# A change to a kernel

A Trainium2 kernel in raw Bass. Each change is traced through the code before it is run; then its result is given, and at the end why.

## The inputs

From the reference program:

~~~python
kernel_name = 'mk_hybrid_d1_jaxref_r8_e00b52'
~~~

The reference program's inputs, by name, type and shape:

~~~text
L0_attn_a_x: float32 [8, 512, 128]
L0_attn_a_w_qkv: float32 [3072, 128]
L0_attn_a_w_fproj: float32 [64, 32]
L0_attn_a_b_fproj: float32 [64]
L0_attn_a_w_out: float32 [128, 1024]
L0_attn_a_b_out: float32 [128]
L0_attn_b_wq: float32 [128, 128]
L0_attn_b_bq: float32 [128]
L0_attn_b_wk: float32 [128, 128]
L0_attn_b_bk: float32 [128]
L0_attn_b_wv: float32 [128, 128]
L0_attn_b_bv: float32 [128]
L0_attn_b_wo: float32 [128, 128]
L0_attn_b_bo: float32 [128]
L0_ffn_w1: float32 [512, 128]
L0_ffn_b1: float32 [512]
L0_ffn_w2: float32 [128, 512]
L0_ffn_b2: float32 [128]
~~~

## The kernel

This version passes the check below. Parts that the changes do not touch are left out, as marked.

~~~python
from contextlib import ExitStack
import numpy as np
import concourse.bass as bass
from concourse import mybir
F32 = mybir.dt.float32
F16 = mybir.dt.float16
BF16 = mybir.dt.bfloat16
ALU = mybir.AluOpType
ACT = mybir.ActivationFunctionType
AX = mybir.AxisListType
P = 128
BATCH, SEQ, DIM = 8, 512, 128
TOKENS = BATCH * SEQ
TILES = TOKENS // P
BLOCK = 512
TPB = BLOCK // P
BLOCKS = TOKENS // BLOCK
EPS = 1e-5
WSCALE = 64.0
# ... lines 20 to 26 left out
B_HEADS, B_HEAD, CHUNK = 16, 8, 128
CHUNKS = SEQ // CHUNK
B_GROUPS = B_HEADS // 4
B_SCALE = float(B_HEAD) ** -0.5
HIDDEN = 512
HT = HIDDEN // P
def at_least(eng, sem, value):
    if not isinstance(value, int) or value > 0:
        eng.wait_ge(sem, value)
class Space:
    def __init__(self, nc, ctx, tag):
        self.nc, self.ctx, self.tag = nc, ctx, tag
    def sb(self, name, shape, dt):
        return self.ctx.enter_context(self.nc.sbuf_tensor(f"{self.tag}_{name}", shape, dt))
    def ps(self, name, shape):
        return self.ctx.enter_context(self.nc.psum_tensor(f"{self.tag}_{name}", shape, F32))
    def sem(self, name):
        return self.ctx.enter_context(self.nc.semaphore(f"{self.tag}_{name}"))
class Norm:
    def __init__(self, s, ident, minus_half, bank):
        self.ident, self.minus_half, self.bank = ident, minus_half, bank
# ... lines 48 to 58 left out
        self.normed_ready = s.sem("normed_ready")
        self.turned = s.sem("turned")
        self.hi_ready = s.sem("xt_hi_ready")
        self.xt_ready = s.sem("xt_ready")
# ... lines 63 to 79 left out
    def pool_rstd(self, pool, n):
        pool.wait_ge(self.moments_ready, n + 1)
        pool.tensor_tensor(self.rstd[:], self.var_eps[:], self.minus_half[:, 0:TPB],
                           ALU.pow).then_inc(self.rstd_ready, 1)
    def dve_apply(self, dve, n, x4):
        dve.wait_ge(self.rstd_ready, n + 1)
        for t in range(TPB):
            dve.tensor_scalar(self.normed[:, t, :], x4[:, t, :], self.mean[:, t:t + 1], self.rstd[:, t:t + 1],
                              ALU.subtract, ALU.mult).then_inc(self.normed_ready, 1)
    def pe_turn(self, pe, n):
        pe.wait_ge(self.normed_ready, TPB * n + TPB)
        for t in range(TPB):
            last = pe.transpose(self.bank[:, t * P:(t + 1) * P], self.normed[:, t, :], self.ident[:])
        last.then_inc(self.turned, 1)
    def act_hi(self, act, n, hi):
        act.wait_ge(self.turned, n + 1)
        act.activation(hi, self.bank[:], ACT.Copy).then_inc(self.hi_ready, 1)
    def dve_lo(self, dve, n, hi, lo):
        dve.wait_ge(self.hi_ready, n + 1)
        dve.tensor_tensor(lo, self.bank[:], hi, ALU.subtract).then_inc(self.xt_ready, 1)
# ... lines 100 to 103 left out
def prepare(nc, d, x_all, ident, minus_half, wa, wf, wb):
    SLICE = KINDS * A_INNER // BLOCKS
# ... lines 106 to 122 left out
        turn_bank = s.ps("turn_bank", [P, BLOCK])
        four_bank = s.ps("four_bank", [P, SEQ])
        alpha_bank = s.ps("alpha_bank", [P, SEQ])
        norm = Norm(s, ident, minus_half, turn_bank)
# ... lines 127 to 138 left out
        bias_added = s.sem("bias_added")
# ... lines 140 to 150 left out
        block = ctx.enter_context(nc.Block())
# ... lines 152 to 170 left out
            def x_block(n):
                return x_all[:, bass.ds(n * TPB, TPB), :]
# ... lines 173 to 195 left out
            dve.tensor_reduce(wf["alpha1"][:], w1_raw[:], AX.X, ALU.add,
                              apply_absolute_value=True).then_inc(alpha1_sum, 1)
            dve.wait_ge(masks_ready, 4)
            dve.scalar_tensor_tensor(out=wf["sign1"][:], in0=w1t_raw[:], scalar=0.0, in1=below[:, 0, :],
                                     op0=ALU.is_gt, op1=ALU.subtract).then_inc(done, 1)
# ... lines 201 to 204 left out
            dve.tensor_scalar(wf["alpha1"][:], wf["alpha1"][:], 1.0 / DIM, None, ALU.mult).then_inc(done, 1)
# ... lines 206 to 216 left out
            dve.tensor_tensor(wf["w2"][:], alpha_bank[:, 0:DIM].unsqueeze(1).to_broadcast([P, HT, DIM]), wf["w2"][:],
                              ALU.mult).then_inc(done, 1)
        @block.gpsimd
        def _(pool):
            def add_bias(n):
                pool.wait_ge(norm.normed_ready, TPB * n + TPB)
                x4 = x_all[:, bass.ds(n * TPB, TPB), :]
                pool.tensor_tensor(x4, x4, b_out[:].unsqueeze(1).to_broadcast([P, TPB, DIM]),
                                   ALU.add).then_inc(bias_added, 1)
# ... lines 226 to 267 left out
def attention_a(nc, x_all, ident, wa):
    xt_hi, xt_lo, w_hi, w_lo, wo, cos, sin, four = (
        wa[k] for k in ("xt_hi", "xt_lo", "w_hi", "w_lo", "wo", "cos", "sin", "four"))
    STEPS = BATCH * A_PAIRS
    UNITS = SEQ // P
    HQ = 2
    HEADCOLS = A_HEAD + 1
    with ExitStack() as ctx:
# ... lines 276 to 284 left out
        unit = s.sb("unit", [P, P], BF16)
        neg_max = s.sb("neg_max", [P, UNITS, HQ], BF16)
# ... lines 287 to 291 left out
        scores = s.ps("scores", [P, HQ, SEQ])
        turned = s.ps("turned", [P, 2, HQ, TPB, P])
        pv = s.ps("pv", [P, 2 * HQ, P])
# ... lines 295 to 306 left out
        scores_ready = s.sem("scores_ready")
# ... lines 308 to 310 left out
        exp_ready = s.sem("exp_ready")
# ... lines 312 to 322 left out
            def __init__(self, number, residue, batch):
                self.number, self.residue, self.batch = number, residue, batch
            def ahead(self, by):
                at = self.residue + by
                return Step(self.number + by, at % A_PAIRS, self.batch + at // A_PAIRS)
# ... lines 328 to 344 left out
        def run(eng, step):
            for n in range(-2, STEPS + 2):
                step(Step(n, n % A_PAIRS, n // A_PAIRS))
# ... lines 348 to 357 left out
        block = ctx.enter_context(nc.Block())
# ... lines 359 to 609 left out
        def _(dve):
# ... lines 611 to 617 left out
            def maxima(g, u):
                n = 4 * g.number + u
                dve.wait_ge(scores_ready, n + 1)
                if not g.first():
                    dve.wait_ge(turned_ready, n - 3)
                dve.tensor_reduce(neg_max[:, u, :], scores[:], AX.X, ALU.max, negate=True).then_inc(max_ready, 1)
# ... lines 624 to 630 left out
            def normalise(g, half):
                n = 2 * g.number + half
                dve.wait_ge(pv_ready, 2 * n + 2)
                dve.reciprocal(inv_sum[:], pv[:, :, A_HEAD]).then_inc(inv_ready, 1)
# ... lines 635 to 639 left out
            def add_out(g):
                dve.wait_ge(sum_ready, g.quad() + 1)
                x4 = x_all[:, bass.ds(g.batch * TPB, TPB), :].rearrange("p t c -> p (t c)")
                dve.tensor_tensor(x4, side[:], x4, ALU.add).then_inc(x_added, 1)
            def step(g):
                last, nxt, later = g.ahead(-1), g.ahead(1), g.ahead(2)
                if g.at(-2):
                    dve.memset(v_hi[:], 1.0).then_inc(ones_set, 1)
                    dve.tensor_copy(unit[:], ident[:]).then_inc(unit_set, 1)
# ... lines 649 to 663 left out
                if nxt.there():
                    maxima(nxt, 0)
                if g.there():
                    probs_lo(g, 2)
                if nxt.there():
                    maxima(nxt, 1)
                if last.there() and last.residue % 4 == 3:
                    add_out(last)
# ... lines 672 to 807 stand in the diff
    HQ = 2
    ROWS = 32
    INTER = B_HEADS * CHUNKS
# ... lines 811 to 816 stand in the diff
        apart = s.sb("apart", [P, TPB], F32)
        squares = s.sb("squares", [P, TPB], F32)
        var_eps = s.sb("var_eps", [P, TPB], F32)
        rstd = s.sb("rstd", [P, TPB], F32)
        shift = s.sb("shift", [P, TPB], F32)
        normed = s.sb("normed", [P, TPB, DIM], F32)
        xt_hi = s.sb("xt_hi", [P, SEQ], F16)
        xt_lo = s.sb("xt_lo", [P, SEQ], F16)
# ... lines 825 to 828 left out
        q_stack = s.sb("q_stack", [P, 2, B_GROUPS, SEQ], F16)
        k_stack = s.sb("k_stack", [P, 2, B_GROUPS, SEQ], F16)
        v_dense = s.sb("v_dense", [P, CHUNKS, DIM], F32)
        v_cols = s.sb("v_cols", [P, 2, CHUNKS, B_HEADS, ROWS], F32)
# ... lines 833 to 841 left out
        vmo_hi = s.sb("vmo_hi", [P, 2, DIM], F16)
        vmo_lo = s.sb("vmo_lo", [P, 2, DIM], F16)
        causal = s.sb("causal", [P, CHUNKS, B_HEADS, CHUNKS], BF16)
        unit = s.sb("unit", [P, P], BF16)
        one_rows = s.sb("one_rows", [P, SEQ], F16)
        mean_col = s.sb("mean_col", [P, 1], F32)
        v_scale = s.sb("v_scale", [P, 1], F32)
# ... lines 849 to 853 left out
        inter_probs = s.sb("inter_probs", [P, CHUNKS + 1, INTER], F32)
        at_hi = s.sb("at_hi", [P, 2, SEQ], F16)
        at_lo = s.sb("at_lo", [P, 2, SEQ], F16)
        neg_max = s.sb("neg_max", [P, 2, UH], BF16)
        probs_t = s.sb("probs_t", [P, 2, HQ, B_GROUPS, CHUNK], F32)
        heads_t = s.sb("heads_t", [P, 2, 4, CHUNK], F32)
        inv_sum = s.sb("inv_sum", [P, B_GROUPS, 4], F32)
# ... lines 861 to 870 stand in the diff
        vm_out = small[0:INTER, 128:128 + DIM]
        tables_set = s.sem("tables_set")
        stacks_zero = s.sem("stacks_zero")
        columns_zero = s.sem("columns_zero")
        rows_zero = s.sem("rows_zero")
        columns_set = s.sem("columns_set")
# ... lines 877 to 881 left out
        normed_ready = s.sem("normed_ready")
        xt_ready = s.sem("xt_ready")
# ... lines 884 to 915 left out
        scores_ready = s.sem("scores_ready")
        max_ready = s.sem("max_ready")
        turned_ready = s.sem("turned_ready")
        exp_ready = s.sem("exp_ready")
        pv_ready = s.sem("pv_ready")
        pv_copied = s.sem("pv_copied")
        back_ready = s.sem("back_ready")
        inv_ready = s.sem("inv_ready")
        back_taken = s.sem("back_taken")
        ot_ready = s.sem("ot_ready")
        ot_hi_ready = s.sem("ot_hi_ready")
        ot_split = s.sem("ot_split")
        op_ready = s.sem("op_ready")
        out_added = s.sem("out_added")
        def is_last(b, steps=1):
# ... lines 931 to 941 stand in the diff
            return x_all[:, bass.ds(n * TPB, TPB), :]
        def chunk(c):
            return slice(c * CHUNK, (c + 1) * CHUNK)
        def unit_heads(u):
            return [2 * (u % 2) + i for i in range(HQ)]
        block = ctx.enter_context(nc.Block())
        @block.tensor
        def _(pe):
            def turn_x(n):
                pe.wait_ge(normed_ready, TPB * n + TPB)
                at_least(pe, at_split, n)
                for t in range(TPB):
                    mm = pe.transpose(side[:, chunk(t)], normed[:, t, :], ident[:])
                mm.then_inc(xt_ready, 1)
# ... lines 956 to 959 left out
            def project_k(n):
                pe.wait_ge(xt_split, n + 1)
                project(1, k_ready)
            def project_q(n):
                pe.wait_ge(k_summed, n + 1)
                project(0, q_ready)
            def project_v(n):
# ... lines 967 to 973 left out
                mm.then_inc(v_ready, 1)
# ... lines 975 to 981 left out
            def means_out(n):
                pe.wait_ge(vm_own, 2 * n + 2)
                three_products(pe, vm_out, vm_own_hi[:].rearrange("p h c -> p (h c)"),
                               vm_own_lo[:].rearrange("p h c -> p (h c)"), w["o_hi"][:],
                               w["o_lo"][:]).then_inc(vmo_ready, 1)
# ... lines 987 to 1008 left out
            def stacks_ready(b):
                pe.wait_ge(k_stacked, MOVES * b + MOVES)
                pe.wait_ge(q_stacked, MOVES * b + MOVES)
            def score(par, u, i, g):
                c, r = u // 2, unit_heads(u)[i]
                rows = slice(ROWS * r, ROWS * r + ROWS)
                return pe.matmul(scores[:, i, g, :], q_stack[rows, par, g, chunk(c)], k_stack[rows, par, g, chunk(c)],
                                 start=True, stop=True)
# ... lines 1017 to 1021 left out
            def both_scores(b, par, u):
# ... lines 1023 to 1033 left out
                for g in range(B_GROUPS):
                    for i in range(HQ):
                        mm = turned_score(par, u, i, g)
                    if g == B_GROUPS - 1:
                        mm.then_inc(turned_ready, 1)
                    if more:
                        for i in range(HQ):
                            mm = score(next_par, next_u, i, g)
                        if g == B_GROUPS - 1:
                            mm.then_inc(scores_ready, 1)
            def values(b, par, u):
# ... lines 1045 to 1047 left out
                pe.wait_ge(exp_ready, UNITS * b + u + 1)
                if u % 2 == 0:
                    at_least(pe, pv_copied, CHUNKS * b + c)
                for i, r in enumerate(unit_heads(u)):
                    for g in range(B_GROUPS):
                        mm = pe.matmul(pv[ROWS * g:ROWS * g + ROWS, r, :], v_cols[:, par, c, 4 * g + r, :],
                                       probs_t[:, u % 2, i, g, :], start=True, stop=True)
# ... lines 1055 to 1060 stand in the diff
                mm.then_inc(back_ready, 1)
            def turn_out(p, par):
                pe.wait_ge(back_taken, CHUNKS * p + CHUNKS)
                if is_last(p, 2):
                    pe.wait_ge(at_split, SEQS)
                    pe.wait_ge(out_added, p)
                else:
                    pe.wait_ge(q_split, p + 3)
                for c in range(CHUNKS):
                    mm = pe.transpose(side[:, chunk(c)], heads_out[:, par, c, :], ident[:])
                mm.then_inc(ot_ready, 1)
            def project_out(p, par):
# ... lines 1073 to 1077 left out
                for c in range(CHUNKS):
# ... lines 1079 to 1082 left out
                    mm = three_products(pe, to, ot_hi[:, chunk(c)], ot_lo[:, chunk(c)], w["o_hi"][:], w["o_lo"][:],
                                        first=False)
                mm.then_inc(op_ready, 1)
            def step(b, par):
                nxt, n, p = 1 - par, b + 1, b - 1
                for u in range(UNITS):
# ... lines 1089 to 1110 left out
                    elif not is_first(b):
                        values(p, nxt, UNITS - 1)
                    if u == 1 and not is_first(b):
                        turn_back(p, 3)
                    if u % 2 == 1 and u > 1:
# ... lines 1116 to 1144 stand in the diff
                act.wait_ge(shift_ready, n + 1)
                at_least(act, xt_ready, n)
                x4 = x_block(n)
                for t in range(TPB):
                    act.activation(normed[:, t, :], x4[:, t, :], ACT.Identity, bias=shift[:, t:t + 1],
                                   scale=rstd[:, t:t + 1]).then_inc(normed_ready, 1)
            def x_hi(n):
                act.wait_ge(xt_ready, n + 1)
                at_least(act, v_ready, n)
                act.activation(xt_hi[:], side[:], ACT.Copy).then_inc(xt_hi_ready, 1)
            def key_hi(n):
                act.wait_ge(k_ready, n + 1)
                at_least(act, k_stacked, MOVES * n)
                act.activation(k_hi[:], side[:], ACT.Copy, scale=1.0 / WSCALE).then_inc(k_hi_ready, 1)
            def query_hi(n):
                act.wait_ge(q_ready, n + 1)
                at_least(act, q_stacked, MOVES * n)
                at_least(act, si_ready, n)
                act.activation(q_hi[:], side[:], ACT.Copy, scale=Q_SCALE).then_inc(q_hi_ready, 1)
            def move_query(n, par, g):
                rows = B_HEAD * 4
                act.wait_ge(q_hi_ready, n + 1)
                at_least(act, turned_ready, UNITS * (n - 1))
                for c in (0, 1):
                    act.dma_start(q_stack[c:P:4, par, g, :], q_hi[g * rows:(g + 1) * rows, :]).then_inc(q_stacked, 16)
            def value_dense(n):
                act.wait_ge(v_ready, n + 1)
                at_least(act, v_columns, n)
                at_least(act, vm_ready, n)
                act.activation(v_dense[:].rearrange("p c f -> p (c f)"), side[:],
                               ACT.Copy).then_inc(v_copied, 1)
            def inter_exps(n):
                act.wait_ge(si_taken, n + 1)
                at_least(act, inter_probs_ready, n)
                act.activation(inter_exp[:], inter[:], ACT.Exp).then_inc(inter_exp_ready, 1)
            def means_hi(n, par):
                act.wait_ge(vmo_ready, n + 1)
                at_least(act, op_ready, n - 1)
                act.activation(vmo_hi[0:INTER, par, :], vm_out, ACT.Copy).then_inc(vmo_hi_ready, 1)
            def inter_hi(n, par):
                act.wait_ge(at_ready, n + 1)
                at_least(act, op_ready, n - 1)
                act.activation(at_hi[:, par, :], side[:], ACT.Copy).then_inc(at_hi_ready, 1)
# ... lines 1188 to 1198 stand in the diff
                act.activation(ot_hi[:], side[:], ACT.Copy).then_inc(ot_hi_ready, 1)
            def step(b, par):
                nxt, n, p = 1 - par, b + 1, b - 1
                for u in range(UNITS):
                    exps(b, u)
                    if not is_last(b):
# ... lines 1205 to 1216 left out
                        if u == 7:
                            means_hi(n, nxt)
                            inter_hi(n, nxt)
                    if u == 3 and not is_first(b):
                        out_hi(p)
                    if u == 0 and not is_first(b):
                        copy_heads(p, 3)
                    if u % 2 == 0 and u > 0:
# ... lines 1225 to 1248 stand in the diff
                rows = B_HEAD * 4
                for g in range(B_GROUPS):
                    for c in copies:
                        sp.dma_start(to[c:P:4, par, g, :], src[g * rows:(g + 1) * rows, :]).then_inc(done, 16)
            def stack(n, par):
                at_least(sp, turned_ready, UNITS * (n - 1))
                sp.wait_ge(k_hi_ready, n + 1)
                move(k_stack, par, (0, 2), k_hi, k_stacked)
                sp.wait_ge(k_split, n + 1)
                move(k_stack, par, (1,), k_lo, k_stacked)
                sp.wait_ge(q_split, n + 1)
                move(q_stack, par, (2,), q_lo, q_stacked)
# ... lines 1261 to 1266 stand in the diff
                pool.wait_ge(moments_ready, n + 1)
                at_least(pool, normed_ready, TPB * n)
                pool.tensor_tensor(rstd[:], var_eps[:], minus_half[:, 0:TPB], ALU.pow).then_inc(rstd_ready, 1)
                pool.wait_ge(rstd_ready, n + 1)
                pool.tensor_tensor(shift[:], neg_mean[:], rstd[:], ALU.mult).then_inc(shift_ready, 1)
# ... lines 1272 to 1278 left out
            def key_means(n):
                own(n, km_hi, km_lo, km_own_hi, km_own_lo, km_split, si_ready, km_own)
            def value_means(n):
                own(n, vm_hi, vm_lo, vm_own_hi, vm_own_lo, vm_split, vmo_ready, vm_own)
            def value_columns(n, par):
# ... lines 1284 to 1289 left out
            def inter_normalise(n):
# ... lines 1291 to 1296 left out
            def step(b, par):
                n = b + 1
                if not is_last(b):
                    key_means(n)
                    if not is_last(b, 2):
                        row_scale(b + 2)
# ... lines 1303 to 1318 stand in the diff
                half = DIM // 2
                x4 = x_block(n)
                at_least(dve, shift_ready, n)
                for t in range(TPB):
                    dve.bn_stats(stats[:, t, :], x4[:, t, :]).then_inc(stats_ready, 1)
                dve.wait_ge(stats_ready, TPB * n + TPB)
                dve.tensor_tensor(neg_mean[:], stats[:, :, 1], stats[:, :, 4], ALU.add).then_inc(moment_steps, 1)
                dve.tensor_tensor(apart[:], stats[:, :, 1], stats[:, :, 4], ALU.subtract).then_inc(moment_steps, 1)
                dve.tensor_tensor(squares[:], stats[:, :, 2], stats[:, :, 5], ALU.add).then_inc(moment_steps, 1)
# ... lines 1328 to 1332 left out
                dve.tensor_tensor(squares[:], squares[:], apart[:], ALU.add).then_inc(moment_steps, 1)
                dve.wait_ge(moment_steps, 6 * n + 6)
                dve.tensor_scalar(var_eps[:], squares[:], 1.0 / DIM, EPS, ALU.mult, ALU.add).then_inc(moments_ready, 1)
            def x_lo(n):
                dve.wait_ge(xt_hi_ready, n + 1)
                dve.tensor_tensor(xt_lo[:], side[:], xt_hi[:], ALU.subtract).then_inc(xt_split, 1)
            def key_lo(n):
# ... lines 1340 to 1342 left out
                dve.tensor_reduce(km_sum[:], side[:].rearrange("p (c t) -> p c t", c=CHUNKS), AX.X,
                                  ALU.add).then_inc(k_summed, 1)
            def key_means(n):
                dve.wait_ge(k_summed, n + 1)
                at_least(dve, km_own, 2 * n)
                dve.tensor_scalar(km_hi[:], km_sum[:], 1.0 / (WSCALE * CHUNK), None, ALU.mult).then_inc(km_split, 1)
# ... lines 1349 to 1351 left out
            def query_lo(n):
                dve.wait_ge(q_hi_ready, n + 1)
                dve.scalar_tensor_tensor(out=q_lo[:], in0=side[:], scalar=Q_SCALE, in1=q_hi[:], op0=ALU.mult,
                                         op1=ALU.subtract).then_inc(q_split, 1)
            def inter_shift(n):
# ... lines 1357 to 1359 left out
                dve.tensor_reduce(inter_max[:], quads(side[:, 0:CHUNKS * INTER]), AX.X, ALU.max).then_inc(si_max, 1)
# ... lines 1361 to 1364 left out
            def inter_sums(n):
                dve.wait_ge(inter_exp_ready, n + 1)
                dve.tensor_reduce(inter_sum[:], inter_exp[:].rearrange("p (i j) -> p i j", j=CHUNKS), AX.X,
                                  ALU.add).then_inc(inter_summed, 1)
# ... lines 1369 to 1371 left out
            def value_means(n):
# ... lines 1373 to 1377 left out
            def means_lo(n, par):
                dve.wait_ge(vmo_hi_ready, n + 1)
                dve.tensor_tensor(vmo_lo[0:INTER, par, :], vm_out, vmo_hi[0:INTER, par, :], ALU.subtract).then_inc(vmo_split, 1)
            def inter_lo(n, par):
                dve.wait_ge(at_hi_ready, n + 1)
                dve.tensor_tensor(at_lo[:, par, :], side[:], at_hi[:, par, :],
                                  ALU.subtract).then_inc(at_split, 1)
# ... lines 1385 to 1391 stand in the diff
                dve.reciprocal(inv_sum[:], back[:, :, :, B_HEAD].rearrange("p r g -> p g r")).then_inc(inv_ready, 1)
                dve.wait_ge(inv_ready, CHUNKS * b + c + 1)
                dve.tensor_tensor(heads_out[:, par, c, :].rearrange("p (g r e) -> p g r e", g=B_GROUPS, r=4),
                                  back[:, :, :, 0:B_HEAD].rearrange("p r g e -> p g r e"),
                                  inv_sum[:].unsqueeze(3).to_broadcast([P, B_GROUPS, 4, B_HEAD]),
                                  ALU.mult).then_inc(back_taken, 1)
# ... lines 1398 to 1400 left out
            def add_out(p):
                dve.wait_ge(op_ready, p + 1)
                x4 = x_block(p)
                dve.scalar_tensor_tensor(out=x4, in0=side[:].rearrange("p (t f) -> p t f", t=TPB),
                                         scalar=1.0 / WSCALE, in1=x4, op0=ALU.mult, op1=ALU.add).then_inc(out_added, 1)
            def step(b, par):
                nxt, n, p = 1 - par, b + 1, b - 1
                for u in range(UNITS):
# ... lines 1409 to 1430 left out
                    if u == 3 and not is_first(b):
                        out_lo(p)
                    if u == 5 and not is_last(b):
                        value_means(n)
                    if u == 6 and not is_first(b):
                        add_out(p)
# ... lines 1437 to 1475 stand in the diff
        x_all = s.sb("x_all", [P, TILES, DIM], F32)
        ident = s.sb("ident", [P, P], F32)
        minus_half = s.sb("minus_half", [P, TPB], F32)
        wf = {"sign1": s.sb("sign1", [P, HIDDEN], F16), "w2": s.sb("w2", [P, HT, DIM], F32),
              "alpha1": s.sb("alpha1", [P, HT], F32),
              "b1": s.sb("b1", [P, HT], F32), "b2": s.sb("b2", [P, DIM], F32)}
        wb = {f"{k}_{half}": s.sb(f"{k}_{half}", [P, DIM], F16) for k in "qkvo" for half in ("hi", "lo")}
        wb["bias_rows"] = s.sb("bias_rows", [P, 4, DIM], F16)
        wb["own_rows"] = s.sb("own_rows", [P, B_HEADS], F16)
        with ExitStack() as keep:
            a = Space(nc, keep, "aw")
            wa = {"xt_hi": a.sb("xt_hi", [P, TOKENS], F16), "xt_lo": a.sb("xt_lo", [P, TOKENS], F16),
                  "w_hi": a.sb("w_hi", [P, KINDS, A_INNER], F16), "w_lo": a.sb("w_lo", [P, KINDS, A_INNER], F16),
                  "wo": a.sb("wo", [P, A_PAIRS, DIM], F32),
                  "cos": a.sb("cos", [P, 2, SEQ], F32), "sin": a.sb("sin", [P, 2, SEQ], F32),
# ... lines 1491 to 1499 stand in the diff
    d["x"] = f["attn_a_x"].reshape(TILES, P, DIM).transpose(1, 0, 2)
    wq, wk, wv = f["attn_a_w_qkv"].reshape(3, A_HEADS, A_HEAD, DIM)
    kinds = [wq, wk, wv]
    d["w_a"] = np.stack([w.reshape(A_INNER, DIM).T for w in kinds], axis=1)
# ... lines 1504 to 1519 left out
    w1, w2 = f["ffn_w1"], f["ffn_w2"]
# ... lines 1521 to 1543 left out
~~~

## The check

Each version is built for the chip and then run in the instruction-level simulator with its race detector on. The run must end, and the outputs must be finite and agree with the reference within bounds. A version can fail by a data race, a semaphore race, a deadlock, NaN or inf, wrong values, a read of memory that it has not written, or a refusal by the build. The simulator fills memory that was never written with NaN and refuses most reads of bytes that still belong to an earlier tile. The race detector takes semaphore waits and drains, with what follows from them, as order. Queue order serves between TensorE's matmuls and transposes, except in the row-tile case below; on another engine it does not order a compute instruction's write after an earlier compute instruction's read, whatever the distance. It also counts as data races, when nothing orders them, two engines on one PSUM bank and 32-partition quadrant, reads included; two matmuls from different row tiles of one tiling mode into one bank and quadrant; and two Pool instructions in which different Q7 cores both read or both write the same 16 partitions, the cores being counted from each operand's start partition. A wait on an engine's compute instruction covers its earlier compute instructions. Most reads of SBUF or PSUM bytes last written under another tensor's name are refused, padding included.

## Change 1, to the kernel above

~~~diff
--- before.py
+++ after.py
@@ -672,136 +672,107 @@
                 if g.there():
                     normalise(g, 0)
             run(dve, step)
-def feed_forward(nc, x_all, ident, minus_half, w, tag, out=None):
-    with ExitStack() as ctx:
+class FeedForward:
+    def __init__(self, nc, ctx, x_all, ident, minus_half, w, tag, banks):
         s = Space(nc, ctx, tag)
-        xt_hi = s.sb("xt_hi", [P, 2, BLOCK], F16)
-        xt_lo = s.sb("xt_lo", [P, 2, BLOCK], F16)
-        hidden = s.sb("hidden", [P, 2, HT, BLOCK], F32)
-        turn_bank = s.ps("turn_bank", [P, BLOCK])
-        up = s.ps("up", [P, HT, BLOCK])
-        down = s.ps("down", [P, TPB, DIM])
-        norm = Norm(s, ident, minus_half, turn_bank)
-        up_ready = s.sem("up_ready")
-        gelu_ready = s.sem("gelu_ready")
-        down_ready = s.sem("down_ready")
-        bias_added = s.sem("bias_added")
-        summed = s.sem("summed")
-        def x_block(n):
-            if isinstance(n, int):
-                return x_all[:, n * TPB:(n + 1) * TPB, :]
-            return x_all[:, bass.ds(n * TPB, TPB), :]
-        def steps(eng, step):
-            with eng.Fori(0, BLOCKS // 2 - 2) as i:
-                step(2 * i, 0)
-                step(2 * i + 1, 1)
-            for n in range(BLOCKS - 4, BLOCKS):
-                step(n, n % 2)
-        def has(n):
-            return not isinstance(n, int) or n < BLOCKS
-        stored = s.sem("stored")
-        block = ctx.enter_context(nc.Block())
-        if out is not None:
-            @block.sync
-            def _(sp):
-                with sp.Fori(0, BLOCKS) as n:
-                    at = bass.ds(n * TPB, TPB)
-                    sp.wait_ge(summed, n + 2)
-                    sp.dma_start(out[:, at, :], x_all[:, at, :]).then_inc(stored, 16)
-                sp.wait_ge(stored, 16 * BLOCKS)
-        @block.tensor
-        def _(pe):
-            def expand(n, par):
-                pe.wait_ge(norm.xt_ready, n + 1)
-                for j in range(HT):
-                    if not (isinstance(n, int) and n == 0):
-                        pe.wait_ge(gelu_ready, HT * n - HT + j + 1)
-                    hid = slice(j * P, (j + 1) * P)
-                    pe.matmul(up[:, j, :], w["sign1"][:, hid], xt_hi[:, par, :], start=True, stop=False)
-                    pe.matmul(up[:, j, :], w["sign1"][:, hid], xt_lo[:, par, :], start=False,
-                              stop=True).then_inc(up_ready, 1)
-            def contract(n, par):
-                pe.wait_ge(gelu_ready, HT * n + HT)
-                pe.wait_ge(summed, n + 1)
-                for t in range(TPB):
-                    tok = slice(t * P, (t + 1) * P)
-                    for j in range(HT):
-                        mm = pe.matmul(down[:, t, :], hidden[:, par, j, tok], w["w2"][:, j, :], start=(j == 0),
-                                       stop=(j == HT - 1))
-                mm.then_inc(down_ready, 1)
-            def step(n, par):
-                if has(n + 1):
-                    expand(n + 1, 1 - par)
-                if has(n + 2):
-                    norm.pe_turn(pe, n + 2)
-                contract(n, par)
-            pe.sem_inc(down_ready, 1)
-            norm.pe_turn(pe, 0)
-            expand(0, 0)
-            norm.pe_turn(pe, 1)
-            steps(pe, step)
-        @block.scalar
-        def _(act):
-            def gelu(n, par, j):
-                act.wait_ge(up_ready, HT * n + j + 1)
-                act.activation(hidden[:, par, j, :], up[:, j, :], ACT.Gelu, bias=w["b1"][:, j:j + 1],
-                               scale=w["alpha1"][:, j:j + 1]).then_inc(gelu_ready, 1)
-            def activate(n, par):
-                at_least(act, down_ready, n)
-                for j in range(HT):
-                    gelu(n, par, j)
-            def step(n, par):
-                if has(n + 1):
-                    activate(n + 1, 1 - par)
-                if has(n + 2):
-                    norm.act_hi(act, n + 2, xt_hi[:, par, :])
-            norm.act_hi(act, 0, xt_hi[:, 0, :])
-            norm.act_hi(act, 1, xt_hi[:, 1, :])
-            activate(0, 0)
-            steps(act, step)
-        @block.gpsimd
-        def _(pool):
-            def add_bias(n):
-                pool.wait_ge(norm.normed_ready, TPB * n + TPB)
-                x4 = x_block(n)
-                pool.tensor_tensor(x4, x4, w["b2"][:].unsqueeze(1).to_broadcast([P, TPB, DIM]),
-                                   ALU.add).then_inc(bias_added, 1)
-            def step(n, par):
-                if has(n + 3):
-                    add_bias(n + 3)
-                if has(n + 4):
-                    norm.pool_rstd(pool, n + 4)
-            for n in range(4):
-                norm.pool_rstd(pool, n)
-                if n < 3:
-                    add_bias(n)
-            steps(pool, step)
-        @block.vector
-        def _(dve):
-            def combine(n):
-                x4 = x_block(n)
-                dve.wait_ge(bias_added, n + 1)
-                dve.wait_ge(down_ready, n + 2)
-                dve.tensor_tensor(x4, x4, down[:], ALU.add).then_inc(summed, 1)
-            def lower(n, par):
-                norm.dve_lo(dve, n, xt_hi[:, par, :], xt_lo[:, par, :])
-            def step(n, par):
-                if has(n + 2):
-                    lower(n + 2, par)
-                if has(n + 3):
-                    norm.dve_apply(dve, n + 3, x_block(n + 3))
-                if has(n + 4):
-                    norm.dve_moments(dve, n + 4, x_block(n + 4))
-                combine(n)
-            dve.sem_inc(summed, 1)
-            norm.dve_moments(dve, 0, x_block(0))
-            for n in range(3):
-                norm.dve_apply(dve, n, x_block(n))
-                norm.dve_moments(dve, n + 1, x_block(n + 1))
-                if n < 2:
-                    lower(n, n)
-            steps(dve, step)
-def attention_b(nc, x_all, ident, minus_half, w):
+        self.x_all, self.w = x_all, w
+        self.xt_hi = s.sb("xt_hi", [P, 2, BLOCK], F16)
+        self.xt_lo = s.sb("xt_lo", [P, 2, BLOCK], F16)
+        self.hidden = s.sb("hidden", [P, 2, HT, BLOCK], F32)
+        self.up = banks[:, 0:HT, :]
+        self.down = banks[:, HT + 1, :].rearrange("p (t c) -> p t c", t=TPB)
+        self.norm = Norm(s, ident, minus_half, banks[:, HT, :])
+        self.up_ready = s.sem("up_ready")
+        self.gelu_ready = s.sem("gelu_ready")
+        self.down_ready = s.sem("down_ready")
+        self.bias_added = s.sem("bias_added")
+        self.summed = s.sem("summed")
+        self.stored = s.sem("stored")
+    def x_block(self, n):
+        return self.x_all[:, n * TPB:(n + 1) * TPB, :]
+    def sp_store(self, sp, out):
+        for n in range(BLOCKS):
+            sp.wait_ge(self.summed, n + 1)
+            sp.dma_start(out[:, n * TPB:(n + 1) * TPB, :], self.x_block(n)).then_inc(self.stored, 16)
+        sp.wait_ge(self.stored, 16 * BLOCKS)
+    def pe_turn(self, pe, n):
+        self.norm.pe_turn(pe, n)
+    def pe_expand(self, pe, n):
+        pe.wait_ge(self.norm.xt_ready, n + 1)
+        for j in range(HT):
+            if n > 0:
+                pe.wait_ge(self.gelu_ready, HT * n - HT + j + 1)
+            hid = slice(j * P, (j + 1) * P)
+            pe.matmul(self.up[:, j, :], self.w["sign1"][:, hid], self.xt_hi[:, n % 2, :], start=True, stop=False)
+            pe.matmul(self.up[:, j, :], self.w["sign1"][:, hid], self.xt_lo[:, n % 2, :], start=False,
+                      stop=True).then_inc(self.up_ready, 1)
+    def pe_contract(self, pe, n):
+        pe.wait_ge(self.gelu_ready, HT * n + HT)
+        at_least(pe, self.summed, n)
+        for t in range(TPB):
+            tok = slice(t * P, (t + 1) * P)
+            for j in range(HT):
+                mm = pe.matmul(self.down[:, t, :], self.hidden[:, n % 2, j, tok], self.w["w2"][:, j, :],
+                               start=(j == 0), stop=(j == HT - 1))
+        mm.then_inc(self.down_ready, 1)
+    def pe_step(self, pe, n):
+        if n + 1 < BLOCKS:
+            self.pe_expand(pe, n + 1)
+        if n + 2 < BLOCKS:
+            self.pe_turn(pe, n + 2)
+        self.pe_contract(pe, n)
+    def act_hi(self, act, n):
+        self.norm.act_hi(act, n, self.xt_hi[:, n % 2, :])
+    def act_gelu(self, act, n):
+        at_least(act, self.down_ready, n - 1)
+        for j in range(HT):
+            act.wait_ge(self.up_ready, HT * n + j + 1)
+            act.activation(self.hidden[:, n % 2, j, :], self.up[:, j, :], ACT.Gelu, bias=self.w["b1"][:, j:j + 1],
+                           scale=self.w["alpha1"][:, j:j + 1]).then_inc(self.gelu_ready, 1)
+    def act_step(self, act, n):
+        if n + 1 < BLOCKS:
+            self.act_gelu(act, n + 1)
+        if n + 2 < BLOCKS:
+            self.act_hi(act, n + 2)
+    def pool_rstd(self, pool, n):
+        self.norm.pool_rstd(pool, n)
+    def pool_bias(self, pool, n):
+        pool.wait_ge(self.norm.normed_ready, TPB * n + TPB)
+        x4 = self.x_block(n)
+        pool.tensor_tensor(x4, x4, self.w["b2"][:].unsqueeze(1).to_broadcast([P, TPB, DIM]),
+                           ALU.add).then_inc(self.bias_added, 1)
+    def pool_ahead(self, pool):
+        for n in range(4):
+            self.pool_rstd(pool, n)
+            if n < 3:
+                self.pool_bias(pool, n)
+    def pool_step(self, pool, n):
+        if n + 3 < BLOCKS:
+            self.pool_bias(pool, n + 3)
+        if n + 4 < BLOCKS:
+            self.pool_rstd(pool, n + 4)
+    def dve_moments(self, dve, n):
+        self.norm.dve_moments(dve, n, self.x_block(n))
+    def dve_apply(self, dve, n):
+        self.norm.dve_apply(dve, n, self.x_block(n))
+    def dve_lo(self, dve, n):
+        self.norm.dve_lo(dve, n, self.xt_hi[:, n % 2, :], self.xt_lo[:, n % 2, :])
+    def dve_sum(self, dve, n):
+        x4 = self.x_block(n)
+        dve.wait_ge(self.bias_added, n + 1)
+        dve.wait_ge(self.down_ready, n + 1)
+        dve.tensor_tensor(x4, x4, self.down, ALU.add).then_inc(self.summed, 1)
+    def dve_step(self, dve, n, x_ready=None):
+        if n + 2 < BLOCKS:
+            self.dve_lo(dve, n + 2)
+        if n + 3 < BLOCKS:
+            self.dve_apply(dve, n + 3)
+        if n + 4 < BLOCKS:
+            if x_ready is not None:
+                dve.wait_ge(x_ready, n + 5)
+            self.dve_moments(dve, n + 4)
+        self.dve_sum(dve, n)
+def after_first_attention(nc, x_all, ident, minus_half, w, wf, out):
     SEQS = BATCH
     UNITS = 2 * CHUNKS
     UH = B_HEADS // 2
@@ -811,6 +782,9 @@
     MOVES = 3 * B_GROUPS * 16
     Q_SCALE = B_SCALE / WSCALE
     with ExitStack() as ctx:
+        banks = Space(nc, ctx, "fb").ps("banks", [P, HT + 2, BLOCK])
+        f1 = FeedForward(nc, ctx, x_all, ident, minus_half, wf, "f1", banks)
+        f2 = FeedForward(nc, ctx, x_all, ident, minus_half, wf, "f2", banks)
         s = Space(nc, ctx, "b")
         stats = s.sb("stats", [P, TPB, 6], F32)
         neg_mean = s.sb("neg_mean", [P, TPB], F32)
@@ -861,10 +835,10 @@
         heads_out = s.sb("heads_out", [P, 2, CHUNKS, DIM], F32)
         ot_hi = s.sb("ot_hi", [P, SEQ], F16)
         ot_lo = s.sb("ot_lo", [P, SEQ], F16)
-        scores = s.ps("scores", [P, HQ, B_GROUPS, CHUNK])
-        turned = s.ps("turned", [P, HQ, B_GROUPS, CHUNK])
-        pv = s.ps("pv", [P, 4, CHUNK])
-        back = s.ps("back", [P, 4, B_GROUPS, ROWS])
+        scores = banks[:, 0:HQ, :].rearrange("p i (g k) -> p i g k", g=B_GROUPS)
+        turned = banks[:, HQ:2 * HQ, :].rearrange("p i (g k) -> p i g k", g=B_GROUPS)
+        pv = banks[:, HT, :].rearrange("p (r k) -> p r k", r=4)
+        back = banks[:, HT + 1, :].rearrange("p (r g e) -> p r g e", r=4, g=B_GROUPS)
         side = s.ps("side", [P, SEQ])
         small = s.ps("small", [P, SEQ])
         v_means = small[:, 0:CHUNKS]
@@ -931,11 +905,6 @@
             return isinstance(b, int) and b >= SEQS - steps
         def is_first(b):
             return isinstance(b, int) and b == 0
-        def run(eng, ahead, step, tail):
-            ahead()
-            for b in range(SEQS):
-                step(b, b % 2)
-            tail()
         def x_block(n):
             if isinstance(n, int):
                 return x_all[:, n * TPB:(n + 1) * TPB, :]
@@ -1055,6 +1024,8 @@
                 mm.then_inc(pv_ready, 1)
             def turn_back(b, c):
                 pe.wait_ge(pv_copied, CHUNKS * b + c + 1)
+                if is_first(b) and c == 0:
+                    pe.wait_ge(f1.summed, BLOCKS)
                 at_least(pe, back_taken, CHUNKS * b + c)
                 for r in range(4):
                     mm = pe.transpose(back[:, r, :, :].rearrange("p g e -> p (g e)"), heads_t[:, c % 2, r, :], ident[:])
@@ -1116,29 +1087,48 @@
                         turn_back(b, u // 2 - 1)
                     if u == 6 and not is_last(b):
                         means_out(n)
-            def ahead():
-                turn_x(0)
-                pe.wait_ge(tables_set, 4)
-                project_k(0)
-                project_q(0)
-                project_v(0)
-                pe.wait_ge(tables_set, 7)
-                inter_scores(0)
-                value_means(0)
-                means_out(0)
-                stacks_ready(0)
-                for g in range(B_GROUPS):
-                    for i in range(HQ):
-                        mm = score(0, 0, i, g)
-                mm.then_inc(scores_ready, 1)
-                turn_inter(0)
-            def tail():
-                p, par = SEQS - 1, (SEQS - 1) % 2
+            def first_feed_forward():
+                f1.pe_turn(pe, 0)
+                f1.pe_expand(pe, 0)
+                f1.pe_turn(pe, 1)
+                for n in range(BLOCKS):
+                    f1.pe_step(pe, n)
+                    if n == 2:
+                        turn_x(0)
+                    if n == 3:
+                        pe.wait_ge(tables_set, 4)
+                        project_k(0)
+                    if n == 4:
+                        project_q(0)
+                    if n == 5:
+                        project_v(0)
+                    if n == 6:
+                        pe.wait_ge(tables_set, 7)
+                        inter_scores(0)
+                        value_means(0)
+            def second_feed_forward(p, par):
                 values(p, par, UNITS - 1)
+                pe.wait_ge(pv_copied, SEQS * CHUNKS)
+                f2.pe_turn(pe, 0)
                 turn_back(p, 3)
+                f2.pe_expand(pe, 0)
                 turn_out(p, par)
+                f2.pe_turn(pe, 1)
                 project_out(p, par)
-            run(pe, ahead, step, tail)
+                pe.wait_ge(back_taken, SEQS * CHUNKS)
+                for n in range(BLOCKS):
+                    f2.pe_step(pe, n)
+            first_feed_forward()
+            means_out(0)
+            stacks_ready(0)
+            for g in range(B_GROUPS):
+                for i in range(HQ):
+                    mm = score(0, 0, i, g)
+            mm.then_inc(scores_ready, 1)
+            turn_inter(0)
+            for b in range(SEQS):
+                step(b, b % 2)
+            second_feed_forward(SEQS - 1, (SEQS - 1) % 2)
         @block.scalar
         def _(act):
             def normalised(n):
@@ -1188,11 +1178,11 @@
             def exps(b, u):
                 act.wait_ge(turned_ready, UNITS * b + u + 1)
                 at_least(act, pv_ready, UNITS * b + u - 1)
-                act.activation(probs_t[:, u % 2, :, :, :], turned[:], ACT.Exp).then_inc(exp_ready, 1)
+                act.activation(probs_t[:, u % 2, :, :, :], turned, ACT.Exp).then_inc(exp_ready, 1)
             def copy_heads(b, c):
                 act.wait_ge(pv_ready, UNITS * b + 2 * c + 2)
                 at_least(act, back_ready, CHUNKS * b + c - 1)
-                act.activation(heads_t[:, c % 2, :, :], pv[:], ACT.Copy).then_inc(pv_copied, 1)
+                act.activation(heads_t[:, c % 2, :, :], pv, ACT.Copy).then_inc(pv_copied, 1)
             def out_hi(p):
                 act.wait_ge(ot_ready, p + 1)
                 at_least(act, op_ready, p)
@@ -1225,24 +1215,43 @@
                         copy_heads(b, u // 2 - 1)
                     if u == 7 and not is_last(b, 2):
                         normalised(b + 2)
-            def ahead():
-                normalised(0)
-                x_hi(0)
-                key_hi(0)
-                query_hi(0)
-                act.wait_ge(stacks_zero, 2)
-                for g in range(B_GROUPS):
-                    move_query(0, 0, g)
-                value_dense(0)
-                normalised(1)
-                inter_exps(0)
-                act.wait_ge(rows_zero, 2)
-                means_hi(0, 0)
-                inter_hi(0, 0)
-            def tail():
-                copy_heads(SEQS - 1, 3)
-                out_hi(SEQS - 1)
-            run(act, ahead, step, tail)
+            def first_feed_forward():
+                f1.act_hi(act, 0)
+                f1.act_hi(act, 1)
+                f1.act_gelu(act, 0)
+                for n in range(BLOCKS):
+                    f1.act_step(act, n)
+                    if n == 1:
+                        normalised(0)
+                    if n == 2:
+                        x_hi(0)
+                    if n == 3:
+                        key_hi(0)
+                    if n == 4:
+                        query_hi(0)
+                        act.wait_ge(stacks_zero, 2)
+                        for g in range(B_GROUPS):
+                            move_query(0, 0, g)
+                    if n == 5:
+                        value_dense(0)
+                        normalised(1)
+                    if n == 6:
+                        inter_exps(0)
+            def second_feed_forward(p):
+                copy_heads(p, 3)
+                f2.act_hi(act, 0)
+                out_hi(p)
+                f2.act_hi(act, 1)
+                f2.act_gelu(act, 0)
+                for n in range(BLOCKS):
+                    f2.act_step(act, n)
+            first_feed_forward()
+            act.wait_ge(rows_zero, 2)
+            means_hi(0, 0)
+            inter_hi(0, 0)
+            for b in range(SEQS):
+                step(b, b % 2)
+            second_feed_forward(SEQS - 1)
         @block.sync
         def _(sp):
             def move(to, par, copies, src, done):
@@ -1261,6 +1270,7 @@
             sp.wait_ge(stacks_zero, 2)
             for n in range(SEQS):
                 stack(n, n % 2)
+            f2.sp_store(sp, out)
         @block.gpsimd
         def _(pool):
             def row_scale(n):
@@ -1303,16 +1313,31 @@
                     value_columns(n, 1 - par)
                     value_means(n)
                     inter_normalise(n)
-            def ahead():
-                row_scale(0)
-                pool.memset(k_stack[:], 0.0).then_inc(stacks_zero, 1)
-                key_means(0)
-                row_scale(1)
-                pool.wait_ge(columns_set, 2)
-                value_columns(0, 0)
-                value_means(0)
-                inter_normalise(0)
-            run(pool, ahead, step, lambda: None)
+            def first_feed_forward():
+                f1.pool_ahead(pool)
+                for n in range(BLOCKS):
+                    f1.pool_step(pool, n)
+                    if n == 0:
+                        pool.memset(k_stack[:], 0.0).then_inc(stacks_zero, 1)
+                    if n == 1:
+                        row_scale(0)
+                    if n == 3:
+                        key_means(0)
+                    if n == 4:
+                        row_scale(1)
+                    if n == 5:
+                        pool.wait_ge(columns_set, 2)
+                        value_columns(0, 0)
+            def second_feed_forward():
+                f2.pool_ahead(pool)
+                for n in range(BLOCKS):
+                    f2.pool_step(pool, n)
+            first_feed_forward()
+            value_means(0)
+            inter_normalise(0)
+            for b in range(SEQS):
+                step(b, b % 2)
+            second_feed_forward()
         @block.vector
         def _(dve):
             def moments(n):
@@ -1385,7 +1410,7 @@
             def maxima(b, u):
                 dve.wait_ge(scores_ready, UNITS * b + u + 1)
                 at_least(dve, turned_ready, UNITS * b + u - 1)
-                dve.tensor_reduce(neg_max[:, u % 2, :], scores[:].rearrange("p i g k -> p (i g) k"), AX.X, ALU.max,
+                dve.tensor_reduce(neg_max[:, u % 2, :], scores.rearrange("p i g k -> p (i g) k"), AX.X, ALU.max,
                                   negate=True).then_inc(max_ready, 1)
             def normalise(b, par, c):
                 dve.wait_ge(back_ready, CHUNKS * b + c + 1)
@@ -1437,39 +1462,68 @@
                     if u == 7 and not is_last(b):
                         means_lo(n, nxt)
                         inter_lo(n, nxt)
-            def ahead():
-                moments(0)
-                dve.tensor_copy(unit[:], ident[:]).then_inc(tables_set, 1)
-                dve.memset(one_rows[:], 1.0).then_inc(tables_set, 1)
-                dve.memset(mean_col[:], 1.0 / (WSCALE * CHUNK)).then_inc(tables_set, 1)
-                dve.memset(v_scale[:], 1.0 / WSCALE).then_inc(columns_set, 1)
-                dve.memset(q_stack[:], 0.0).then_inc(stacks_zero, 1)
-                dve.memset(v_cols[:], 0.0).then_inc(columns_zero, 1)
-                dve.memset(causal[:], 0.0).then_inc(columns_zero, 1)
-                dve.memset(vmo_hi[:], 0.0).then_inc(rows_zero, 1)
-                dve.memset(vmo_lo[:], 0.0).then_inc(rows_zero, 1)
-                dve.memset(inter_probs[:, CHUNKS, :], 0.0).then_inc(tables_set, 1)
-                x_lo(0)
-                key_lo(0)
-                key_means(0)
-                query_lo(0)
-                dve.wait_ge(columns_zero, 2)
-                dve.memset(v_cols[:, :, :, :, B_HEAD:B_HEAD + 1], 1.0).then_inc(columns_set, 1)
-                for c in range(CHUNKS - 1):
-                    dve.memset(causal[:, c, :, c + 1:CHUNKS], -1e30).then_inc(tables_set, 1)
-                inter_shift(0)
-                value_means(0)
-                moments(1)
-                inter_sums(0)
-                dve.wait_ge(rows_zero, 2)
-                means_lo(0, 0)
-                inter_lo(0, 0)
-                maxima(0, 0)
-            def tail():
+            def first_feed_forward():
+                f1.dve_moments(dve, 0)
+                for n in range(3):
+                    f1.dve_apply(dve, n)
+                    f1.dve_moments(dve, n + 1)
+                    if n < 2:
+                        f1.dve_lo(dve, n)
+                for n in range(BLOCKS):
+                    f1.dve_step(dve, n)
+                    if n == 0:
+                        dve.wait_ge(f1.summed, 1)
+                        moments(0)
+                        dve.memset(one_rows[:], 1.0).then_inc(tables_set, 1)
+                        dve.tensor_copy(unit[:], ident[:]).then_inc(tables_set, 1)
+                        dve.memset(mean_col[:], 1.0 / (WSCALE * CHUNK)).then_inc(tables_set, 1)
+                        dve.memset(v_scale[:], 1.0 / WSCALE).then_inc(columns_set, 1)
+                    if n == 1:
+                        dve.memset(q_stack[:], 0.0).then_inc(stacks_zero, 1)
+                        dve.memset(inter_probs[:, CHUNKS, :], 0.0).then_inc(tables_set, 1)
+                    if n == 2:
+                        x_lo(0)
+                        dve.memset(causal[:], 0.0).then_inc(columns_zero, 1)
+                        dve.memset(vmo_hi[:], 0.0).then_inc(rows_zero, 1)
+                        dve.memset(vmo_lo[:], 0.0).then_inc(rows_zero, 1)
+                    if n == 3:
+                        key_lo(0)
+                        key_means(0)
+                        dve.wait_ge(f1.summed, 2)
+                        moments(1)
+                    if n == 4:
+                        query_lo(0)
+                        dve.memset(v_cols[:], 0.0).then_inc(columns_zero, 1)
+                        dve.wait_ge(columns_zero, 2)
+                        dve.memset(v_cols[:, :, :, :, B_HEAD:B_HEAD + 1], 1.0).then_inc(columns_set, 1)
+                    if n == 5:
+                        for c in range(CHUNKS - 1):
+                            dve.memset(causal[:, c, :, c + 1:CHUNKS], -1e30).then_inc(tables_set, 1)
+                    if n == 6:
+                        inter_shift(0)
+                        value_means(0)
+            def second_feed_forward():
+                f2.dve_moments(dve, 0)
+                for n in range(3):
+                    f2.dve_apply(dve, n)
+                    f2.dve_moments(dve, n + 1)
                 normalise(SEQS - 1, (SEQS - 1) % 2, 3)
+                f2.dve_lo(dve, 0)
                 out_lo(SEQS - 1)
+                f2.dve_lo(dve, 1)
                 add_out(SEQS - 1)
-            run(dve, ahead, step, tail)
+                for n in range(BLOCKS):
+                    f2.dve_step(dve, n, out_added)
+            first_feed_forward()
+            inter_sums(0)
+            dve.wait_ge(rows_zero, 2)
+            means_lo(0, 0)
+            inter_lo(0, 0)
+            maxima(0, 0)
+            for b in range(SEQS):
+                step(b, b % 2)
+            dve.wait_ge(out_added, 4)
+            second_feed_forward()
 def program(nc, d, out):
     with ExitStack() as ctx:
         s = Space(nc, ctx, "m")
@@ -1491,9 +1545,7 @@
                   "four": a.sb("four", [P, 2, SEQ], F32)}
             prepare(nc, d, x_all, ident, minus_half, wa, wf, wb)
             attention_a(nc, x_all, ident, wa)
-        feed_forward(nc, x_all, ident, minus_half, wf, "f1")
-        attention_b(nc, x_all, ident, minus_half, wb)
-        feed_forward(nc, x_all, ident, minus_half, wf, "f2", out)
+        after_first_attention(nc, x_all, ident, minus_half, wb, wf, out)
 def layouts(a):
     f = {k[3:]: np.ascontiguousarray(v) for k, v in a.items()}
     d = {}
~~~

### Trace

1. Hunks in order.
- `feed_forward` becomes class `FeedForward`: own xt_hi, xt_lo, hidden, Norm and semaphores; PSUM from `banks`. The `sem_inc` primings and `Fori` loops go.
- A [P, 6, 512] `banks` tensor is added, with `f1` and `f2`. scores and turned become banks 0-1 and 2-3, pv bank 4, back bank 5.
- `run` is removed. `turn_back` gains a wait on `f1.summed`.
- PE, ACT, Pool and DVE interleave f1 with the preparation of sequence 0, and f2 with the tail of the last sequence.
- SP appends `f2.sp_store`.
- `exps`, `copy_heads` and `maxima` drop `[:]`. `program` calls one function.

2. Space. `banks` is 6 banks, side and small one each: 8 of 8. In SBUF each FeedForward adds 2 + 2 + 16 KiB plus Norm (normed 2 KiB and small tiles), about 45 KiB for both. The attention tiles sum to roughly 75 KiB and x_all is 16 KiB. Attention A's large tiles sit in the closed `keep` stack. The total is far below 208 KiB.

3. Does removing the priming shift a count? `dve_sum(n)` waits down_ready n+1 where it was n+2; `pe_contract` waits summed n where it was n+1; `act_gelu(n)` waits down_ready n-1 where it was n. For n=2, hidden slot 0 was read by contract(0), which gives down_ready 1, and the wait is 1. The counts match the one removed increment.

4. f1 start on DVE: apply(0), moments(1), lo(0), apply(1), moments(2), lo(1), apply(2), moments(3); then step 0 does lo(2), apply(3). `normed` is one buffer, indexed `self.normed[:, t, :]` with no slot. What keeps apply(1) from overwriting data that turn(0) still reads? lo(0) waits hi_ready 1, ACT raised that after turned 1, and turned 1 follows the four transposes. In f1 every apply(n+1) has lo(n) in front of it, up to step 4, with lo(6) then apply(7).

5. f1 bank handovers. Up banks 0-3: contract(7) waits gelu_ready 32, so ACT has left them before `score(0, 0, i, g)`. Bank 4: expand(7) waits xt_ready 8, so its readers are done before pv. Bank 5: `pe.wait_ge(f1.summed, BLOCKS)` stands before the first write of back; contract(n) in f1 waits summed n. These hold.

6. Can the f1 interleaving stall? tables_set: three increments at DVE n=0 and one at n=1 give 4, wanted by PE at n=3; three more at n=5 give 7, wanted at PE n=6. Sequence-0 moments are at DVE n=0, row_scale at Pool n=1, normalised at ACT n=1, turn_x at PE n=2, x_hi at ACT n=2, x_lo at DVE n=2, project_k at PE n=3, key_hi and key_lo at n=3, project_q and query_hi at n=4. stacks_zero 2 comes from Pool n=0 and DVE n=1. columns_set 2 comes from DVE n=0 and n=4, wanted at Pool n=5. Each producer precedes its consumer's slot, so no cycle shows.

7. x_all reads: moments(0) has `dve.wait_ge(f1.summed, 1)` and moments(1) has summed 2. Later blocks: PE waits summed before contract(n), and DVE then waits on down_ready, which carries the order. Block 7 is read only at step 5, after turn_back's summed 8 wait and DVE's back_ready waits.

8. f2's x: `dve.wait_ge(out_added, 4)` covers moments of blocks 0-3. Step n asks out_added n+5: 5 at step 0 and 8 at step 3, with add_out(7) already issued. The counts fit. Bank 4 on PE: `pe.wait_ge(pv_copied, SEQS * CHUNKS)` = 32 precedes f2.pe_turn(0). Bank 5: back_taken 32 precedes contract(0). Up banks: the last exps on turned is covered by values(7) waiting exp_ready.

9. f2 start on DVE differs from step 4. The lines are `f2.dve_moments(dve, 0)`, then for n in 0..2 `f2.dve_apply(dve, n)` and `f2.dve_moments(dve, n + 1)`, with no `dve_lo` in the loop; then normalise, lo(0), out_lo, lo(1), add_out. What now holds apply(1) until turn(0) has read `normed`? `dve_apply` waits only `rstd_ready, n + 1`. `pool_rstd(1)` waits moments_ready 2; `pool_bias(0)` before it waits normed_ready 4. Both are fed by DVE, and neither depends on PE.

10. PE side: turn(0) waits pv_copied 32 and normed_ready 4. pv_copied 32 comes from ACT's copy_heads(7, 3), after values and the last exps; it follows DVE maxima in step 7, not apply(1). So the four transposes of block 0's normed are unordered with apply(1)'s four writes to the same bytes. normed_ready 4 orders only apply(0) before the read.

11. Further on: turn(1) comes after expand(0), which waits xt_ready 1, that is lo(0), and DVE issues lo(0) after apply(2). By then normed holds block 2, so turn(1) transposes block 2 where block 1 is due. That is wrong on every schedule, if the run gets so far.

12. Could left-out lines of Norm close this? The body of `dve_moments` is not printed. Were it to wait for turned n, moments(2) would need turn(1), which PE issues after expand(0), which needs lo(0) later on DVE: a deadlock. No placement of a wait in moments can make the order right for all three applies. The printed indexing gives one buffer, since pe_turn and dve_apply take no slot from n. The outcome is a fault either way.

13. Remaining places: sp_store waits f2.summed n+1 and its x block, fine. `f2.act_hi(0)` then out_hi(p) on ACT: turned 1 comes early, and ot_ready needs back_taken, which DVE gives after its applies; no cycle there.

14. Weighing. In f2's opening, DVE overwrites the single `normed` without the lo(n) wait that protected it. The race of apply(1) against turn(0) comes first and is seen by the detector on any timing; wrong values from turn(1) follow behind it. A deadlock needs an unseen wait. The forecast is a data race.

Verdict before the run: it fails with a data race (chance of passing: 4 in 100).

### Result

The version failed with a data race.

~~~text
RaceCondition: Single-core race (core 0)
WRITE(f2_normed) without proper synchronization with prior op READ(f2_normed) which is PE instruction #18562, but this WRITE is only synchronized with PE instructions through #18553.
Prior Instruction I-28830 :  PE Matmult wait:S[f2_normed_ready]>=4 out=[dt.float32@fb_banks_set+2048:[[3072, 128], [1, 128]]] in=[dt.float32@m_ident_set:[[128, 128], [1, 128]], dt.float32@f2_normed_set:[[512, 128], [1, 128]]] start_tensor_calc=True stop_tensor_calc=True is_transpose=True tile_size=(128, 128) tile_position=(0, 0) 
Current Instruction I-31342 : DVE TensorScalarPtr wait:S[f2_rstd_ready]>=2 out=[dt.float32@f2_normed_set:[[512, 128], [1, 128]]] in=[dt.float32@m_x_all_set+512:[[4096, 128], [1, 128]], dt.float32@f2_mean_set:[[4, 128], [1, 1]], dt.float32@f2_rstd_set:[[4, 128], [1, 1]]] op0=AluOpType.subtract reverse0=False op1=AluOpType.mult reverse1=False apply_transpose=False is_tensor_scalar_addr=False is_scalar_tensor_tensor=False is_tensor_tensor_scan=False negate_second_output=False  update:S[f2_normed_ready]++1
~~~

## Trying a fix

Steps 9 and 10 found it: I-28830 is `f2.pe_turn(0)`, waiting `f2_normed_ready` 4, and I-31342 is apply(1), waiting only `f2_rstd_ready` 2 before writing `f2_normed`. The repair tried here puts lo(n) before apply(n+1), as in f1, with normalise before lo(0).

~~~diff
--- before.py
+++ after.py
@@ -1505,11 +1505,14 @@
             def second_feed_forward():
                 f2.dve_moments(dve, 0)
-                for n in range(3):
-                    f2.dve_apply(dve, n)
-                    f2.dve_moments(dve, n + 1)
+                f2.dve_apply(dve, 0)
+                f2.dve_moments(dve, 1)
                 normalise(SEQS - 1, (SEQS - 1) % 2, 3)
                 f2.dve_lo(dve, 0)
+                f2.dve_apply(dve, 1)
+                f2.dve_moments(dve, 2)
                 out_lo(SEQS - 1)
                 f2.dve_lo(dve, 1)
+                f2.dve_apply(dve, 2)
+                f2.dve_moments(dve, 3)
                 add_out(SEQS - 1)
                 for n in range(BLOCKS):
~~~

The chain turn(n), hi(n), lo(n), apply(n+1) now holds in f2, and turn(1) also writes bank 4 only after lo(0) has read it. No count or space changes. Deadlock is the new risk: turn(0) needs only apply(0), turn_out needs normalise and lo(0), and out_lo needs turn_out, all in that order on DVE. A second fault in f2's steps could still show, but they match f1's, so a pass is likely. Chance of passing: 88 in 100.

The patched version passed the check.

The run confirms that apply(1) after lo(0) cures the fault in the simulator; the patched version was not run on a chip. DVE gives up running all three applies ahead of `normalise`; the interleaving stays. The forecast's "turn(0) needs only apply(0)" is false: `pe.wait_ge(pv_copied, SEQS * CHUNKS)` stands before it too. Its "with normalise before lo(0)" is a choice and not a need: lo(0) waits only for `hi_ready`, and PE issues turn(0) before `turn_back(p, 3)`. "out_lo needs turn_out" rests partly on left-out lines of `out_lo`. No printed place repeats the slip.

## Why change 1 failed

A buffer that one engine reads and another rewrites needs, before the rewrite, a wait that follows the last read; the code and the message both show this. In the old prologue, `lower(n, n)` stood before the next apply. A chip would compute wrong values (not run): the Trainium skill, "Trainium Architecture — The Big Picture", says engines synchronise only through semaphores, and turn(1) follows expand(0), which waits for lo(0), issued after apply(2), so it reads block 2.

The trace in hindsight. Steps 9 and 10 decided it. Step 7's claim that block 7 "is read only at step 5" rests on left-out lines, as does the calling order of `moments` inside `step`. Step 6's "Each producer precedes its consumer's slot" is false as worded: `turn_x(0)`, `x_hi(0)` and `x_lo(0)` all stand at n=2, each in its own engine's queue. Its conclusion stands, since the patched run met no deadlock. Step 12 guesses about the unprinted `dve_moments`; the result settles it, since the run reached the race and no wait in it covered turn(0). Step 11's second fault is absent from the patched version: there lo(1), which needs turn(1), stands before apply(2). The patched version keeps the class, the bank sharing and the counts of steps 3, 5, 6 and 8, and the simulator accepts them.

To carry over. When a software-pipelined prologue is interleaved with other work, check for each rewrite of a buffer slot that an earlier wait on the same engine still follows the other engine's last read; here that wait sat inside `dve_lo`, which the change moved behind all three applies.
